# A change to a kernel

A Trainium2 kernel in raw Bass. Each change is traced through the code before it is run; then its result is given, and at the end why.

## The inputs

From the reference program:

~~~python
kernel_name = 'mk_adaln_d1_jaxref_r4_4b7ff3'
_drawn_inputs = setup_inputs
def setup_inputs(seed: int=0):
    np.random.seed(seed)
    _w = jnp.asarray
    def _L0_attn_setup():
        import jax, jax.numpy as jnp
        import numpy as np
        B, S, D = (4, 512, 256)
        key = jax.random.key(seed)
        kx, kq, kk, kv = jax.random.split(key, 4)
        bound = float(np.sqrt(6.0 / (D + D)))
        return {'x': jax.random.normal(kx, (B, S, D), dtype=jnp.float32), 'WQ': jax.random.uniform(kq, (D, D), jnp.float32, -bound, bound), 'WK': jax.random.uniform(kk, (D, D), jnp.float32, -bound, bound), 'WV': jax.random.uniform(kv, (D, D), jnp.float32, -bound, bound)}
    _L0_attn_in = _L0_attn_setup()
    def _L0_ffn_setup():
        import jax, jax.numpy as jnp
        import numpy as np
        D_MODEL = 256
        M = 64
        INNER = 16
        key = jax.random.key(seed)
        ks = jax.random.split(key, 9)
        def init(k, shape, fan_in):
            bound = 1.0 / np.sqrt(fan_in)
            return jax.random.uniform(k, shape, jnp.float32, -bound, bound)
        x = jax.random.normal(ks[0], (16, 1024, D_MODEL), dtype=jnp.float32)
        Win = init(ks[1], (D_MODEL, M), D_MODEL)
        bin_ = init(ks[2], (M,), D_MODEL)
        W1 = init(ks[3], (M, INNER), 1)
        b1 = init(ks[4], (M, INNER), 1)
        W2 = init(ks[5], (M, INNER), INNER)
        b2 = init(ks[6], (M,), INNER)
        Wout = init(ks[7], (M, D_MODEL), M)
        bout = init(ks[8], (D_MODEL,), M)
        return {'x': x, 'Win': Win, 'bin_': bin_, 'W1': W1, 'b1': b1, 'W2': W2, 'b2': b2, 'Wout': Wout, 'bout': bout}
    _L0_ffn_in = _L0_ffn_setup()
    _L0_c = _w((lambda *s: np.random.randn(*s).astype(np.float32) * 0.05)(8, 256))
    _L0_wmod = _w((lambda *s: np.random.randn(*s).astype(np.float32) * 0.05)(256, 6 * 256) * 256 ** (-0.5))
    _d = {'L0_attn_x': _L0_attn_in['x'], 'L0_attn_WQ': _L0_attn_in['WQ'], 'L0_attn_WK': _L0_attn_in['WK'], 'L0_attn_WV': _L0_attn_in['WV'], 'L0_ffn_Win': _L0_ffn_in['Win'], 'L0_ffn_bin_': _L0_ffn_in['bin_'], 'L0_ffn_W1': _L0_ffn_in['W1'], 'L0_ffn_b1': _L0_ffn_in['b1'], 'L0_ffn_W2': _L0_ffn_in['W2'], 'L0_ffn_b2': _L0_ffn_in['b2'], 'L0_ffn_Wout': _L0_ffn_in['Wout'], 'L0_ffn_bout': _L0_ffn_in['bout'], 'L0_c': _L0_c, 'L0_wmod': _L0_wmod}
    _x0 = _d['L0_attn_x']
    _d['L0_attn_x'] = jax.random.normal(jax.random.fold_in(jax.random.key(seed), 1), (8, 512, 256), dtype=_x0.dtype)
    del _x0
    return _d
def setup_inputs(seed=0):
    import zlib
    import numpy as np
    out = dict(_drawn_inputs(seed))
    spreads = {}
    factors = {'L0_ffn_Win': 3.397, 'L0_ffn_bin_': 8.0, 'L0_ffn_W1': 3.351, 'L0_ffn_bout': 3.224}
    for name, (base, spread) in spreads.items():
        noise = np.random.default_rng([zlib.crc32(name.encode()), seed]).standard_normal(out[name].shape)
        drawn = base * np.exp(spread * noise) if base else spread * noise
        out[name] = jnp.asarray(drawn.astype(out[name].dtype))
    for name, factor in factors.items():
        out[name] = (out[name] * factor).astype(out[name].dtype)
    return out
~~~

## The kernel

This version passes the check below. Parts that the changes do not touch are left out, as marked.

~~~python
import concourse.bass as bass
from concourse import mybir
from contextlib import ExitStack
def adaln_layer(nc, x, WQ, WK, WV, Win, bin_, W1, b1, W2, b2, Wout, bout, c, wmod, out):
    fp32, fp32r, bf16 = mybir.dt.float32, mybir.dt.float32r, mybir.dt.bfloat16
    ALU, ACT, AX = mybir.AluOpType, mybir.ActivationFunctionType, mybir.AxisListType
    B, S, D = x.shape
    P = 128
    NT = S // P
    KD = D // P
    M, INNER = W1.shape
    NJ = INNER // 2
    HALF = NT // 2
    SCALE = float(D) ** -0.5
    EPS = 1e-5
    GATE_MIN = 0.25
    MASKED = -1.0e38
    SA, CA, GA, SB, CB, GB = range(6)
    MIN_N = 256
    RING = 8
    ctx = ExitStack()
    with ctx:
        def sb(name, shape, dt=fp32):
            return ctx.enter_context(nc.sbuf_tensor(name, shape, dt))
        def sem(name):
            return ctx.enter_context(nc.semaphore(name))
        def f(ap):
            return ap.bitcast(fp32)
        ident = sb("ident", [P, P])
        ident_bf = sb("ident_bf", [P, P], bf16)
        mask_bf = sb("mask_bf", [P, P], bf16)
        minus_half = sb("minus_half", [P, NT])
        ones2 = sb("ones2", [2, P], fp32r)
# ... lines 34 to 42 left out
        win = sb("win", [P, KD, 2, M])
        wout = sb("wout", [P, D])
        w1c = sb("w1c", [P, NJ])
        b1c = sb("b1c", [P, NJ])
        w2c = sb("w2c", [P, NJ])
        b2c = sb("b2c", [P, 1])
        binc = sb("binc", [P, 1])
        relu_bias = sb("relu_bias", [P, NJ])
# ... lines 51 to 57 left out
        mod = sb("mod", [P, 4, KD, B])
# ... lines 59 to 68 left out
        gates = sb("gates", [P, B, 2, D])
        bout2 = sb("bout2", [2, B, D], fp32r)
        xs = sb("xs", [P, B, NT, D])
        stat = [sb(f"stat{n}", [P, NT, 6]) for n in (1, 2)]
        mv = [sb(f"mv{n}", [P, NT, 2]) for n in (1, 2)]
        veps = [sb(f"veps{n}", [P, NT]) for n in (1, 2)]
        rstd = [sb(f"rstd{n}", [P, NT]) for n in (1, 2)]
        negmean = [sb(f"negmean{n}", [P, NT]) for n in (1, 2)]
        xn = [sb(f"xn{n}", [P, NT, D]) for n in (1, 2)]
        h_full = [sb(f"h_full{n}", [P, KD, S]) for n in (1, 2)]
# ... lines 79 to 85 left out
        den = sb("den", [P, NT])
        rden = sb("rden", [P, NT])
        probs = [sb(f"probs{i}", [P, (i + 1) * P]) for i in range(NT)]
        GROUPS = [[0, 1], [2], [3]]
        pt_hi = [sb(f"pt_hi{g}", [P, sum(i + 1 for i in q), P], fp32r) for g, q in enumerate(GROUPS)]
        pt_lo = [sb(f"pt_lo{g}", [P, sum(i + 1 for i in q), P], fp32r) for g, q in enumerate(GROUPS)]
        NG = len(GROUPS)
        y = sb("y", [P, NT, D])
        ffn = sb("ffn", [P, NT, D])
        relu = [sb(f"relu{k}", [P, S]) for k in range(RING)]
        acc = sb("acc", [P, S])
        wog = sb("wog", [P, D])
        def pt_slot(i, j):
            g = next(n for n, q in enumerate(GROUPS) if i in q)
            return g, sum(k + 1 for k in GROUPS[g] if k < i) + j
        def bank(name):
            return ctx.enter_context(nc.psum_tensor(name, [P, S], fp32))
        A = [bank("A0"), bank("A1")]
        SC = [bank("B0"), bank("B1")]
        C = [bank("C0"), bank("C1")]
        E = [bank("D0"), bank("D1")]
        gate_dram = nc.dram_tensor("gate_scratch", [B, 2 * D], fp32)
        bout_dram = nc.dram_tensor("bout_scratch", [2, B, D], fp32)
# ... lines 109 to 120 left out
        aggr_d = [sem(f"aggr_d{n}") for n in (1, 2)]
        veps_d = [sem(f"veps_d{n}") for n in (1, 2)]
        rstd_p = [sem(f"rstd_p{n}") for n in (1, 2)]
        negmean_d = [sem(f"negmean_d{n}") for n in (1, 2)]
        xn_p = [sem(f"xn_p{n}") for n in (1, 2)]
        xT_pe = [sem(f"xT_pe{n}") for n in (1, 2)]
        h_full_a = [sem(f"h_full_a{n}") for n in (1, 2)]
        h_hi_a, h_lo_d = sem("h_hi_a"), sem("h_lo_d")
        t_pe, t_hi_a, t_lo_d = sem("t_pe"), sem("t_hi_a"), sem("t_lo_d")
        v_pe, v_hi_a, v_lo_d = sem("v_pe"), sem("v_hi_a"), sem("v_lo_d")
        sc_pe, max_d, exp_a = sem("sc_pe"), sem("max_d"), sem("exp_a")
        pt_pe, pt_hi_a, pt_lo_d = sem("pt_pe"), sem("pt_hi_a"), sem("pt_lo_d")
        rden_d, pv_pe, y_d, x2_p = sem("rden_d"), sem("pv_pe"), sem("y_d"), sem("x2_p")
        s_pe, relu_a, acc_d = sem("s_pe"), sem("relu_a"), sem("acc_d")
        wog_p = sem("wog_p")
        o_pe, ffn_a, fin_p, stored = sem("o_pe"), sem("ffn_a"), sem("fin_p"), sem("stored")
        block = ctx.enter_context(nc.Block())
        LAST_LAG = 3
        def steps(step):
            for i in range(-1, B + LAST_LAG):
                step(i, lambda b: 0 <= b < B)
        @block.sync
        def _(sp):
            x_v = x.rearrange("b (i p) d -> p b i d", p=P)
            out_v = out.rearrange("b (i p) d -> p b i d", p=P)
            def load(b):
                sp.dma_start(xs[:, b, :, :], x_v[:, b, :, :]).then_inc(x_in, 16)
            def store(b, h):
                sp.wait_ge(fin_p, 2 * b + h + 1)
                sp.dma_start(out_v[:, b, HALF * h:HALF * (h + 1), :],
                             xs[:, b, HALF * h:HALF * (h + 1), :]).then_inc(stored, 16)
            load(0)
            sp.dma_start(wq[:, :, :], WQ.rearrange("(k p) e -> p k e", p=P)).then_inc(wqk_in, 16)
            sp.dma_start(wk[:, :, :], WK.rearrange("(k p) e -> p k e", p=P)).then_inc(wqk_in, 16)
            sp.dma_start(wv[:, :, :], WV.rearrange("(k p) e -> p k e", p=P)).then_inc(wv_in, 16)
            for r in range(2):
                sp.dma_start(win[:, :, r, :], Win.rearrange("(k p) m -> p k m", p=P)).then_inc(win_in, 16)
            sp.wait_ge(b2_zero, 1)
            for r in range(2):
                q = slice(r * M, (r + 1) * M)
                sp.dma_start(w1c[q, :], W1[:, r * NJ:(r + 1) * NJ]).then_inc(small_in, 16)
                sp.dma_start(b1c[q, :], b1[:, r * NJ:(r + 1) * NJ]).then_inc(small_in, 16)
                sp.dma_start(w2c[q, :], W2[:, r * NJ:(r + 1) * NJ]).then_inc(small_in, 16)
                sp.dma_start(binc[q, :], bin_.rearrange("(m a) -> m a", a=1)).then_inc(small_in, 16)
                sp.dma_start(wout[q, :], Wout[:, :]).then_inc(small_in, 16)
            sp.dma_start(b2c[0:M, :], b2.rearrange("(m a) -> m a", a=1)).then_inc(small_in, 16)
            for b in (1, 2):
                sp.wait_ge(x_in, 16 * b)
                load(b)
            sp.wait_ge(gate_rows, 1)
            sp.dma_start(gate_dram[:, :], gate[:, :, :].rearrange("b n d -> b (n d)")).then_inc(gate_out, 16)
            sp.wait_ge(gate_out, 16)
            sp.dma_start(gates[:, :, :, :].rearrange("p b n d -> p (b n d)"),
                         gate_dram[:, :].rearrange("b n -> (b n)").partition_broadcast(P)).then_inc(gates_in, 16)
            sp.wait_ge(bout_steps, 3)
            sp.dma_start(bout_dram[0, :, :], f(boutg_hi[:, :])).then_inc(bout_out, 16)
            sp.dma_start(bout_dram[1, :, :], f(boutg_lo[:, :])).then_inc(bout_out, 16)
            sp.wait_ge(bout_out, 32)
            sp.dma_start(f(bout2[:, :, :]), bout_dram[:, :, :]).then_inc(bout2_in, 16)
            def step(i, live):
                if live(i + 3):
                    sp.wait_ge(x_in, 16 * (i + 3))
                    load(i + 3)
                if live(i - 3):
                    store(i - 3, 0)
                    store(i - 3, 1)
            steps(lambda i, live: step(i, live) if i >= 0 else None)
            sp.wait_ge(stored, 2 * B * 16)
        @block.gpsimd
        def _(pool):
            pool.memset(b2c[:, :], 0.0).then_inc(b2_zero, 1)
            pool.memset(ident[:, :], 0.0).then_inc(consts, 1)
            pool.memset(mask_bf[:, :], 0.0).then_inc(consts, 1)
            pool.memset(minus_half[:, :], -0.5).then_inc(consts, 1)
            pool.memset(f(ones2[:, :]), 1.0).then_inc(consts, 1)
            pool.memset(ident_bf[:, :], 0.0).then_inc(consts, 1)
            pool.wait_ge(consts, 5)
            for m in (ident, ident_bf):
                pool.affine_select(out=m[:, :], in_=m[:, :], compare_op=ALU.not_equal, fill=1.0, base=0,
                                   pattern=[[-1, P]], channel_multiplier=1).then_inc(consts, 1)
            pool.affine_select(out=mask_bf[:, :], in_=mask_bf[:, :], compare_op=ALU.is_ge, fill=MASKED, base=0,
                               pattern=[[-1, P]], channel_multiplier=1).then_inc(consts, 1)
            def rsqrt(n, b):
                pool.wait_ge(veps_d[n], b + 1)
                if first(b):
                    pool.wait_ge(xn_p[n], NT * b)
                pool.tensor_tensor(rstd[n][:, :], veps[n][:, :], minus_half[:, :], ALU.pow).then_inc(rstd_p[n], 1)
            def normalise(n, b):
                pool.wait_ge(negmean_d[n], b + 1)
                pool.wait_ge(rstd_p[n], b + 1)
                if first(b):
                    pool.wait_ge(xT_pe[n], KD * b)
                for i in range(NT):
                    pool.tensor_scalar(xn[n][:, i, :], xs[:, b, i, :], negmean[n][:, i:i + 1], rstd[n][:, i:i + 1],
                                       ALU.add, ALU.mult).then_inc(xn_p[n], 1)
            def first(b):
                return not (isinstance(b, int) and b == 0)
            def gate_wout(b):
                if not first(b):
                    pool.wait_ge(small_in, 11 * 16)
                    pool.wait_ge(gates_in, 16)
                if first(b):
                    pool.wait_ge(o_pe, 2 * b)
                pool.tensor_tensor(wog[:, :], wout[:, :], gates[:, b, 1, :], ALU.mult).then_inc(wog_p, 1)
            def add_attention(b, h):
                pool.wait_ge(y_d, NT * b + HALF * (h + 1))
                q = slice(HALF * h, HALF * (h + 1))
                pool.tensor_tensor(xs[:, b, q, :], xs[:, b, q, :], y[:, q, :], ALU.add).then_inc(x2_p, 1)
            def finish(b, h):
                pool.wait_ge(ffn_a, 2 * b + h + 1)
                q = slice(HALF * h, HALF * (h + 1))
                pool.tensor_tensor(xs[:, b, q, :], xs[:, b, q, :], ffn[:, q, :], ALU.add).then_inc(fin_p, 1)
            def start_sum(b):
                if not first(b):
                    pool.wait_ge(small_in, 11 * 16)
                pool.wait_ge(relu_a, NJ * b + 1)
                if first(b):
                    pool.wait_ge(o_pe, 2 * b)
                pool.tensor_scalar(acc[:, :], relu[0][:, :], w2c[:, 0:1], b2c[:, 0:1], ALU.mult,
                                   ALU.add).then_inc(acc_d, 1)
            def step(i, live):
                if live(i - 2):
                    add_attention(i - 2, 1)
                if live(i - 3):
                    gate_wout(i - 3)
                if live(i - 2):
                    rsqrt(1, i - 2)
                    normalise(1, i - 2)
                if live(i - 3):
                    finish(i - 3, 0)
                    finish(i - 3, 1)
                if live(i - 1):
                    add_attention(i - 1, 0)
                if live(i - 2):
                    start_sum(i - 2)
                if live(i + 1):
                    rsqrt(0, i + 1)
                    normalise(0, i + 1)
            steps(step)
        @block.scalar
        def _(act):
            act.dma_start(c_sb[:, :], c).then_inc(c_in, 16)
            wm = wmod.rearrange("(k p) (q d) -> p k q d", p=P, d=D)
            act.dma_start(wmod_sb[:, :, SA:CA + 1, :], wm[:, :, SA:CA + 1, :]).then_inc(wmod_in, 16)
            act.dma_start(wmod_sb[:, :, GA:GB + 1, :], wm[:, :, GA:GB + 1, :]).then_inc(wmod2_in, 16)
            act.dma_start(bout_sb[:, :], bout.partition_broadcast(B)).then_inc(bout_in, 16)
            act.wait_ge(cT_sb, 1)
            act.activation(cT_exp[:, :], cT[:, :], ACT.Exp, scale=-1.0).then_inc(c_exped, 1)
            for n, dst in enumerate((wqT, wkT)):
                act.wait_ge(wT_pe, n + 1)
                act.activation(dst[:, :, :], SC[n][:, :].rearrange("p (k d) -> p k d", k=KD), ACT.Copy).then_inc(wT_sb, 1)
            act.wait_ge(m_pe, 1)
            act.activation(m_hi[:, :, :], C[0][:, :].rearrange("p (k d) -> p k d", k=KD), ACT.Copy,
                           scale=SCALE).then_inc(m_hi_sb, 1)
            def modulate(n, b):
                for k in range(KD):
                    act.wait_ge(xT_pe[n], KD * b + k + 1)
                    if n == 0 and first(b) is False and k == 0:
                        act.wait_ge(mod_sb, 1)
                    if n == 1 and first(b) is False and k == 0:
                        act.wait_ge(mod_sb, 2)
                    if first(b) and k == 0:
                        act.wait_ge(h_lo_d if n == 0 else s_pe, (KD if n == 0 else 1) * b)
                    act.activation(h_full[n][:, k, :], (A, E)[n][k][:, :], ACT.Identity,
                                   bias=mod[:, 2 * n, k, b:b + 1],
                                   scale=mod[:, 2 * n + 1, k, b:b + 1]).then_inc(h_full_a[n], 1)
            def first(b):
                return not (isinstance(b, int) and b == 0)
            def round_h(b, k):
                if k == 0 and first(b):
                    act.wait_ge(sc_pe, NT * b)
                    act.wait_ge(v_pe, 2 * b)
                act.wait_ge(h_full_a[0], KD * b + k + 1)
                act.activation(h_hi[:, k, :], h_full[0][:, k, :], ACT.Copy).then_inc(h_hi_a, 1)
            def exps(b, i):
                act.wait_ge(max_d, NT * b + i + 1)
                if first(b):
                    act.wait_ge(pt_pe, NG * b)
                    act.wait_ge(rden_d, b)
                act.activation(probs[i][:, :], SC[i % 2][:, 0:(i + 1) * P], ACT.Exp, bias=negmax[:, i:i + 1],
                               accum_out=den[:, i:i + 1]).then_inc(exp_a, 1)
            def round_pt(b, g):
                n = pt_hi[g].shape[1]
                act.wait_ge(pt_pe, NG * b + g + 1)
                if first(b):
                    act.wait_ge(pv_pe, 2 * b)
                act.activation(pt_hi[g][:, :, :], C[g % 2][:, 0:n * P].rearrange("p (n q) -> p n q", q=P),
                               ACT.Copy).then_inc(pt_hi_a, 1)
            def round_t(b, m):
                act.wait_ge(t_pe, KD * b + m + 1)
                if first(b):
                    act.wait_ge(sc_pe, NT * b)
                act.activation(t_hi[:, m, :], A[m][:, :], ACT.Copy).then_inc(t_hi_a, 1)
            def round_v(b, h):
                act.wait_ge(v_pe, 2 * b + h + 1)
                if first(b):
                    act.wait_ge(pv_pe, 2 * b)
                act.activation(v_hi[:, HALF * h:HALF * (h + 1), :], A[h][:, :].rearrange("p (i d) -> p i d", d=D),
                               ACT.Copy).then_inc(v_hi_a, 1)
            def copy_ffn(b, h):
                act.wait_ge(o_pe, 2 * b + h + 1)
                if first(b):
                    act.wait_ge(fin_p, 2 * (b - 1) + h + 1)
                act.activation(ffn[:, HALF * h:HALF * (h + 1), :], E[1 - h][:, :].rearrange("p (i d) -> p i d", d=D),
                               ACT.Copy).then_inc(ffn_a, 1)
            def relus(b, j):
                if j == 0:
                    act.wait_ge(s_pe, b + 1)
                    if not first(b):
                        act.wait_ge(rbias, 2)
                n = NJ * b + j
                if first(b) or j >= RING:
                    act.wait_ge(acc_d, n - RING + 1)
                act.activation(relu[j % RING][:, :], E[0][:, :], ACT.Relu, bias=relu_bias[:, j:j + 1],
                               scale=w1c[:, j:j + 1]).then_inc(relu_a, 1)
            def step(i, live):
                if live(i - 3):
                    relus(i - 3, 4)
                if live(i - 1):
                    exps(i - 1, 0)
                if live(i - 3):
                    relus(i - 3, 5)
                if live(i - 1):
                    exps(i - 1, 1)
                    round_v(i - 1, 0)
                if live(i - 3):
                    relus(i - 3, 6)
                if live(i - 1):
                    exps(i - 1, 2)
                    round_v(i - 1, 1)
                if live(i - 3):
                    relus(i - 3, 7)
                if live(i - 1):
                    exps(i - 1, 3)
                    round_pt(i - 1, 0)
                    round_pt(i - 1, 1)
                if live(i):
                    modulate(0, i)
                if live(i - 3):
                    copy_ffn(i - 3, 0)
                    copy_ffn(i - 3, 1)
                if live(i):
                    round_h(i, 0)
                    round_h(i, 1)
                if live(i - 1):
                    round_pt(i - 1, 2)
                if live(i - 2):
                    modulate(1, i - 2)
                if live(i):
                    round_t(i, 0)
                if live(i - 2):
                    relus(i - 2, 0)
                    relus(i - 2, 1)
                if live(i):
                    round_t(i, 1)
                if live(i - 2):
                    relus(i - 2, 2)
                    relus(i - 2, 3)
            steps(step)
        @block.tensor
        def _(pe):
            def three(dst, lhs, rhs, parts, inc=None, open_=False):
                n = len(parts)
                for q, part in enumerate(parts):
                    lh, ll, rh, rl = lhs[0](part), lhs[1](part), rhs[0](part), rhs[1](part)
                    pe.matmul(dst, ll, rh, start=(q == 0), stop=False)
                    pe.matmul(dst, lh, rl, start=False, stop=False)
                    mm = pe.matmul(dst, lh, rh, start=False, stop=(q == n - 1 and not open_))
                return mm
            def first(b):
                return not (isinstance(b, int) and b == 0)
            pe.wait_ge(consts, 8)
            pe.wait_ge(c_in, 16)
            for k in range(KD):
                mm = pe.transpose(E[0][:, k * B:(k + 1) * B], c_sb[:, k * P:(k + 1) * P], ident[0:B, 0:B])
            mm.then_inc(cT_pe, 1)
            pe.wait_ge(wqk_in, 32)
            for n, w in enumerate((wq, wk)):
# ... lines 399 to 403 left out
            def make_m():
                pe.wait_ge(wT_sb, 2)
                for d in range(KD):
                    for e in range(KD):
                        mm = pe.matmul(C[0][:, d * D:(d + 1) * D], wqT[:, e, d * P:(d + 1) * P], wkT[:, e, :],
                                       start=(e == 0), stop=(e == KD - 1))
                mm.then_inc(m_pe, 1)
            def modulation(n, qs):
                if n == 1:
# ... lines 413 to 415 left out
                for q, which in enumerate(qs):
                    for k in range(KD):
                        for e in range(KD):
                            col = ((2 * n + q) * KD + k) * B
                            mm = pe.matmul(E[1][:, col:col + B], wmod_sb[:, e, which, k * P:(k + 1) * P],
                                           siluT[:, e, :], start=(e == 0), stop=(e == KD - 1))
                mm.then_inc(mod_pe, 1)
            def transpose_x(n, b):
                pe.wait_ge(xn_p[n], NT * (b + 1))
                if n == 0 and first(b):
                    pe.wait_ge(v_lo_d, 2 * b)
                if n == 1:
                    pe.wait_ge(gate_steps, 3)
                    if first(b):
                        pe.wait_ge(ffn_a, 2 * b)
                for k in range(KD):
                    for i in range(NT):
                        mm = pe.transpose((A, E)[n][k][:, i * P:(i + 1) * P], xn[n][:, i, k * P:(k + 1) * P], ident[:, :])
                    mm.then_inc(xT_pe[n], 1)
            def project_t(b, m):
                if not first(b):
                    pe.wait_ge(m_lo_sb, 1)
                pe.wait_ge(h_lo_d, KD * (b + 1))
                three(A[m][:, :],
                      [lambda k, w=w: w[:, k, m * P:(m + 1) * P] for w in (m_hi, m_lo)],
                      [lambda k, w=w: w[:, k, :] for w in (h_hi, h_lo)], range(KD)).then_inc(t_pe, 1)
            def project_v(b, h):
                if not first(b):
                    pe.wait_ge(w_lo_sb, 1)
                pe.wait_ge(t_lo_d, KD * b + h + 1)
                for n in range(HALF):
                    i = HALF * h + n
                    mm = three(A[h][:, n * D:(n + 1) * D],
                               [lambda k, w=w, i=i: w[:, k, i * P:(i + 1) * P] for w in (h_hi, h_lo)],
                               [lambda k, w=w: w[:, k, :] for w in (wv_hi, wv_lo)], range(KD))
                mm.then_inc(v_pe, 1)
            def scores(b, i):
                if i == 0:
                    pe.wait_ge(t_lo_d, KD * (b + 1))
                if first(b) or i >= 2:
                    pe.wait_ge(exp_a, NT * b + i - 1)
                width = max((i + 1) * P, MIN_N)
                dst = SC[i % 2]
                three(dst[:, 0:width],
                      [lambda k, w=w: w[:, k, i * P:(i + 1) * P] for w in (t_hi, t_lo)],
                      [lambda k, w=w: w[:, k, 0:width] for w in (h_hi, h_lo)], range(KD), open_=True)
                pe.matmul(dst[:, i * P:(i + 1) * P], ident_bf[:, :], mask_bf[:, :], start=False,
                          stop=True).then_inc(sc_pe, 1)
            def transpose_p(b, g):
                pe.wait_ge(exp_a, NT * b + GROUPS[g][-1] + 1)
                if g < 2:
                    if first(b):
                        pe.wait_ge(y_d, NT * b)
                else:
                    pe.wait_ge(pt_lo_d, NG * b + 1)
                for i in GROUPS[g]:
                    for j in range(i + 1):
                        s = pt_slot(i, j)[1]
                        mm = pe.transpose(C[g % 2][:, s * P:(s + 1) * P], probs[i][:, j * P:(j + 1) * P], ident[:, :])
                mm.then_inc(pt_pe, 1)
            def attend(b, h):
                pe.wait_ge(pt_lo_d, NG * b + 2 + h)
                pe.wait_ge(v_lo_d, 2 * b + 1 + h)
                for n in range(HALF):
                    i = HALF * h + n
                    g = pt_slot(i, 0)[0]
                    mm = three(C[1 - h][:, n * D:(n + 1) * D],
                               [lambda j, w=w: w[g][:, pt_slot(i, j)[1], :] for w in (pt_hi, pt_lo)],
                               [lambda j, w=w: w[:, j, :] for w in (v_hi, v_lo)], range(i + 1))
                mm.then_inc(pv_pe, 1)
            def hidden(b):
                if not first(b):
                    pe.wait_ge(win_in, 32)
                pe.wait_ge(h_full_a[1], KD * (b + 1))
                for k in range(KD):
                    mm = pe.matmul(E[0][:, :], win[:, k, :, :].rearrange("p r m -> p (r m)"), h_full[1][:, k, :],
                                   start=(k == 0), stop=(k == KD - 1))
                mm.then_inc(s_pe, 1)
            def output(b, h):
                if h == 0:
                    pe.wait_ge(acc_d, NJ * (b + 1))
                    pe.wait_ge(wog_p, b + 1)
                    if not first(b):
                        pe.wait_ge(bout2_in, 16)
                for n in range(HALF):
                    i = HALF * h + n
                    dst = E[1 - h][:, n * D:(n + 1) * D]
                    pe.matmul(dst, acc[:, i * P:(i + 1) * P], wog[:, :], start=True, stop=False)
                    mm = pe.matmul(dst, ones2[:, :], bout2[:, b, :], start=False, stop=True)
                mm.then_inc(o_pe, 1)
            def set_up_rest():
                pe.wait_ge(wmod2_in, 16)
                modulation(1, (SB, CB))
                modulation(2, (GA, GB))
            def gate_rows_():
                pe.wait_ge(gate_steps, 5)
                for n in range(2):
                    for k in range(KD):
                        mm = pe.transpose(C[1][0:B, n * D + k * P:n * D + (k + 1) * P],
                                          gateT[:, (n * KD + k) * B:(n * KD + k + 1) * B], ident[:, :])
                mm.then_inc(gate_pe, 1)
            def step(i, live):
                if live(i - 1):
                    scores(i - 1, 0)
                    scores(i - 1, 1)
                    project_v(i - 1, 0)
                    scores(i - 1, 2)
                    project_v(i - 1, 1)
                    scores(i - 1, 3)
                    transpose_p(i - 1, 0)
                    transpose_p(i - 1, 1)
                if live(i):
                    transpose_x(0, i)
                if not first(i):
                    set_up_rest()
                if live(i - 3):
                    output(i - 3, 0)
                    output(i - 3, 1)
                if live(i - 1):
                    transpose_p(i - 1, 2)
                    attend(i - 1, 0)
                if live(i - 2):
                    transpose_x(1, i - 2)
                if live(i):
                    project_t(i, 0)
                if not first(i):
                    gate_rows_()
                if live(i - 2):
                    hidden(i - 2)
                if live(i):
                    project_t(i, 1)
                if live(i - 1):
                    attend(i - 1, 1)
            pe.wait_ge(siluT_sb, 1)
            pe.wait_ge(wmod_in, 16)
            modulation(0, (SA, CA))
            make_m()
            def run(i, live):
                if i >= 0:
                    step(i, live)
            steps(run)
        @block.vector
        def _(dve):
            def first(b):
                return not (isinstance(b, int) and b == 0)
            def token_stats(n, b, h):
                if n == 0:
                    dve.wait_ge(x_in, 16 * (b + 1))
                else:
                    dve.wait_ge(x2_p, 2 * b + h + 1)
                if first(b):
                    dve.wait_ge(aggr_d[n], NT * b)
                for i in range(HALF * h, HALF * (h + 1)):
                    dve.bn_stats(stat[n][:, i, :], xs[:, b, i, :]).then_inc(stat_d[n], 1)
            def aggregate(n, b):
                if first(b):
                    dve.wait_ge(veps_d[n], b)
                    dve.wait_ge(negmean_d[n], b)
                for i in range(NT):
                    dve.wait_ge(stat_d[n], NT * b + i + 1)
                    dve.bn_aggr(mv[n][:, i, :], stat[n][:, i, :]).then_inc(aggr_d[n], 1)
                dve.wait_ge(aggr_d[n], NT * (b + 1))
                if first(b):
                    dve.wait_ge(rstd_p[n], b)
                dve.tensor_scalar(veps[n][:, :], mv[n][:, :, 1], EPS, None, ALU.add).then_inc(veps_d[n], 1)
                if first(b):
                    dve.wait_ge(xn_p[n], NT * b)
                dve.tensor_scalar(negmean[n][:, :], mv[n][:, :, 0], -1.0, None, ALU.mult).then_inc(negmean_d[n], 1)
# ... lines 584 to 591 left out
            def low_t(b, m):
                dve.wait_ge(t_hi_a, KD * b + m + 1)
                dve.tensor_tensor(t_lo[:, m, :], A[m][:, :], f(t_hi[:, m, :]), ALU.subtract).then_inc(t_lo_d, 1)
            def low_v(b, h):
                dve.wait_ge(v_hi_a, 2 * b + h + 1)
                q = slice(HALF * h, HALF * (h + 1))
                dve.tensor_tensor(v_lo[:, q, :], A[h][:, :].rearrange("p (i d) -> p i d", d=D), f(v_hi[:, q, :]),
                                  ALU.subtract).then_inc(v_lo_d, 1)
            def row_max(b, i):
                dve.wait_ge(sc_pe, NT * b + i + 1)
                if first(b):
                    dve.wait_ge(exp_a, NT * (b - 1) + i + 1)
                dve.tensor_reduce(negmax[:, i:i + 1], SC[i % 2][:, 0:(i + 1) * P], AX.X, ALU.max,
                                  negate=True).then_inc(max_d, 1)
            def low_pt(b, g):
                n = pt_hi[g].shape[1]
                dve.wait_ge(pt_hi_a, NG * b + g + 1)
                dve.tensor_tensor(pt_lo[g][:, :, :], C[g % 2][:, 0:n * P].rearrange("p (n q) -> p n q", q=P),
                                  f(pt_hi[g][:, :, :]), ALU.subtract).then_inc(pt_lo_d, 1)
            def recip(b):
                dve.wait_ge(exp_a, NT * (b + 1))
                if first(b):
                    dve.wait_ge(y_d, NT * b)
                dve.reciprocal(rden[:, :], den[:, :]).then_inc(rden_d, 1)
            def weigh(b, h):
                if h == 0 and first(b) is False:
                    dve.wait_ge(gates_in, 16)
                dve.wait_ge(rden_d, b + 1)
                dve.wait_ge(pv_pe, 2 * b + h + 1)
                if first(b):
                    dve.wait_ge(x2_p, 2 * b)
                for n in range(HALF):
                    i = HALF * h + n
                    dve.scalar_tensor_tensor(y[:, i, :], C[1 - h][:, n * D:(n + 1) * D], rden[:, i:i + 1],
                                             gates[:, b, 0, :], ALU.mult, ALU.mult).then_inc(y_d, 1)
            def accumulate(b, j):
                n = NJ * b + j
                dve.wait_ge(relu_a, n + 1)
                dve.wait_ge(acc_d, n)
                dve.scalar_tensor_tensor(acc[:, :], relu[j % RING][:, :], w2c[:, j:j + 1], acc[:, :],
                                         ALU.mult, ALU.add).then_inc(acc_d, 1)
            dve.wait_ge(cT_pe, 1)
            dve.tensor_copy(cT[:, :], E[0][:, 0:KD * B]).then_inc(cT_sb, 1)
            dve.wait_ge(c_exped, 1)
            dve.tensor_scalar(cT_den[:, :], cT_exp[:, :], 1.0, None, ALU.add).then_inc(c_steps, 1)
            dve.wait_ge(c_steps, 1)
            dve.reciprocal(cT_sig[:, :], cT_den[:, :]).then_inc(c_steps, 1)
            dve.wait_ge(c_steps, 2)
            dve.tensor_tensor(siluT[:, :, :].rearrange("p k b -> p (k b)"), cT[:, :], cT_sig[:, :],
                              ALU.mult).then_inc(siluT_sb, 1)
            statistics(0, 0)
            def mod_columns(n):
# ... lines 644 to 728 left out
                    accumulate(i - 2, 3)
                if live(i - 1):
                    token_stats(1, i - 1, 0)
            def run(i, live):
                if i == 2:
                    set_up_ffn()
                if i >= 0:
                    step(i, live)
            steps(run)
_IN = ["L0_attn_x", "L0_attn_WQ", "L0_attn_WK", "L0_attn_WV", "L0_ffn_Win", "L0_ffn_bin_", "L0_ffn_W1",
       "L0_ffn_b1", "L0_ffn_W2", "L0_ffn_b2", "L0_ffn_Wout", "L0_ffn_bout", "L0_c", "L0_wmod"]
def kernel(**inputs):
    import numpy as np
    import concourse.bacc as bacc
    from concourse.bass_utils import run_bass_kernel_spmd
    nc = bacc.Bacc("TRN2", target_bir_lowering=False, num_devices=1)
    arrays, args = {}, []
    for name in _IN:
        a = np.ascontiguousarray(inputs[name])
        arrays[name] = a
        args.append(nc.dram_tensor(name, a.shape, mybir.dt.from_np(a.dtype), kind="ExternalInput").ap())
    out = nc.dram_tensor("out", arrays["L0_attn_x"].shape, mybir.dt.float32, kind="ExternalOutput").ap()
    adaln_layer(nc, *args, out)
    return run_bass_kernel_spmd(nc, [arrays], core_ids=[0]).results[0]["out"]
~~~

## The check

Each version is built for the chip and then run in the instruction-level simulator with its race detector on. The run must end, and the outputs must be finite and agree with the reference within bounds. A version can fail by a data race, a semaphore race, a deadlock, NaN or inf, wrong values, a read of memory that it has not written, or a refusal by the build. The simulator fills memory that was never written with NaN and refuses most reads of bytes that still belong to an earlier tile.

## Change 1, to the kernel above

~~~diff
--- before.py
+++ after.py
@@ -17,7 +17,6 @@
     MASKED = -1.0e38
     SA, CA, GA, SB, CB, GB = range(6)
     MIN_N = 256
-    RING = 8
     ctx = ExitStack()
     with ctx:
         def sb(name, shape, dt=fp32):
@@ -92,9 +91,9 @@
         NG = len(GROUPS)
         y = sb("y", [P, NT, D])
         ffn = sb("ffn", [P, NT, D])
-        relu = [sb(f"relu{k}", [P, S]) for k in range(RING)]
-        acc = sb("acc", [P, S])
-        wog = sb("wog", [P, D])
+        relu = [sb(f"relu{k}", [P, S]) for k in range(NJ)]
+        acc = [sb(f"acc{n}", [P, S]) for n in range(2)]
+        wog = [sb(f"wog{n}", [P, D]) for n in range(2)]
         def pt_slot(i, j):
             g = next(n for n, q in enumerate(GROUPS) if i in q)
             return g, sum(k + 1 for k in GROUPS[g] if k < i) + j
@@ -134,10 +133,16 @@
         s_pe, relu_a, acc_d = sem("s_pe"), sem("relu_a"), sem("acc_d")
         wog_p = sem("wog_p")
         o_pe, ffn_a, fin_p, stored = sem("o_pe"), sem("ffn_a"), sem("fin_p"), sem("stored")
+        end_stat, end_aggr, end_var = sem("end_stat"), sem("end_aggr"), sem("end_var")
+        end_rstd, end_xn, end_xT = sem("end_rstd"), sem("end_xn"), sem("end_xT")
+        end_h, end_s, end_relu = sem("end_h"), sem("end_s"), sem("end_relu")
+        end_acc = [sem(f"end_acc{h}") for h in range(2)]
+        end_o, end_fin, end_stored = sem("end_o"), sem("end_fin"), sem("end_stored")
         block = ctx.enter_context(nc.Block())
-        LAST_LAG = 3
+        def expand_bank(b, k):
+            return (A if b == B - 2 else E)[k]
         def steps(step):
-            for i in range(-1, B + LAST_LAG):
+            for i in range(-1, B):
                 step(i, lambda b: 0 <= b < B)
         @block.sync
         def _(sp):
@@ -185,7 +190,14 @@
                     store(i - 3, 0)
                     store(i - 3, 1)
             steps(lambda i, live: step(i, live) if i >= 0 else None)
-            sp.wait_ge(stored, 2 * B * 16)
+            for b in (B - 3, B - 2):
+                store(b, 0)
+                store(b, 1)
+            for i in range(NT):
+                sp.wait_ge(end_fin, i + 1)
+                sp.dma_start(out_v[:, B - 1, i, :], xs[:, B - 1, i, :]).then_inc(end_stored, 16)
+            sp.wait_ge(stored, 2 * (B - 1) * 16)
+            sp.wait_ge(end_stored, NT * 16)
         @block.gpsimd
         def _(pool):
             pool.memset(b2c[:, :], 0.0).then_inc(b2_zero, 1)
@@ -219,9 +231,9 @@
                 if not first(b):
                     pool.wait_ge(small_in, 11 * 16)
                     pool.wait_ge(gates_in, 16)
-                if first(b):
-                    pool.wait_ge(o_pe, 2 * b)
-                pool.tensor_tensor(wog[:, :], wout[:, :], gates[:, b, 1, :], ALU.mult).then_inc(wog_p, 1)
+                if b >= 2:
+                    pool.wait_ge(o_pe, 2 * (b - 1))
+                pool.tensor_tensor(wog[b % 2][:, :], wout[:, :], gates[:, b, 1, :], ALU.mult).then_inc(wog_p, 1)
             def add_attention(b, h):
                 pool.wait_ge(y_d, NT * b + HALF * (h + 1))
                 q = slice(HALF * h, HALF * (h + 1))
@@ -234,9 +246,9 @@
                 if not first(b):
                     pool.wait_ge(small_in, 11 * 16)
                 pool.wait_ge(relu_a, NJ * b + 1)
-                if first(b):
-                    pool.wait_ge(o_pe, 2 * b)
-                pool.tensor_scalar(acc[:, :], relu[0][:, :], w2c[:, 0:1], b2c[:, 0:1], ALU.mult,
+                if b >= 2:
+                    pool.wait_ge(o_pe, 2 * (b - 1))
+                pool.tensor_scalar(acc[b % 2][:, :], relu[0][:, :], w2c[:, 0:1], b2c[:, 0:1], ALU.mult,
                                    ALU.add).then_inc(acc_d, 1)
             def step(i, live):
                 if live(i - 2):
@@ -257,6 +269,42 @@
                     rsqrt(0, i + 1)
                     normalise(0, i + 1)
             steps(step)
+            def end_normalise(h):
+                pool.wait_ge(end_var, 2 * (h + 1))
+                q = slice(HALF * h, HALF * (h + 1))
+                if h == 0:
+                    pool.wait_ge(xn_p[1], NT * (B - 1))
+                pool.tensor_tensor(rstd[1][:, q], veps[1][:, q], minus_half[:, q], ALU.pow).then_inc(end_rstd, 1)
+                pool.wait_ge(end_rstd, h + 1)
+                if h == 0:
+                    pool.wait_ge(xT_pe[1], KD * (B - 1))
+                for i in range(HALF * h, HALF * (h + 1)):
+                    pool.tensor_scalar(xn[1][:, i, :], xs[:, B - 1, i, :], negmean[1][:, i:i + 1], rstd[1][:, i:i + 1],
+                                       ALU.add, ALU.mult).then_inc(end_xn, 1)
+            def end_start_sum(h):
+                pool.wait_ge(end_relu, NJ * h + 1)
+                if h == 0:
+                    pool.wait_ge(o_pe, 2 * (B - 2))
+                q = slice(HALF * P * h, HALF * P * (h + 1))
+                pool.tensor_scalar(acc[(B - 1) % 2][:, q], relu[0][:, q], w2c[:, 0:1], b2c[:, 0:1], ALU.mult,
+                                   ALU.add).then_inc(end_acc[h], 1)
+            add_attention(B - 2, 1)
+            gate_wout(B - 3)
+            rsqrt(1, B - 2)
+            normalise(1, B - 2)
+            gate_wout(B - 2)
+            add_attention(B - 1, 0)
+            start_sum(B - 2)
+            end_normalise(0)
+            add_attention(B - 1, 1)
+            end_normalise(1)
+            finish(B - 3, 0)
+            finish(B - 3, 1)
+            end_start_sum(0)
+            gate_wout(B - 1)
+            finish(B - 2, 0)
+            end_start_sum(1)
+            finish(B - 2, 1)
         @block.scalar
         def _(act):
             act.dma_start(c_sb[:, :], c).then_inc(c_in, 16)
@@ -281,7 +329,7 @@
                         act.wait_ge(mod_sb, 2)
                     if first(b) and k == 0:
                         act.wait_ge(h_lo_d if n == 0 else s_pe, (KD if n == 0 else 1) * b)
-                    act.activation(h_full[n][:, k, :], (A, E)[n][k][:, :], ACT.Identity,
+                    act.activation(h_full[n][:, k, :], (A[k] if n == 0 else expand_bank(b, k))[:, :], ACT.Identity,
                                    bias=mod[:, 2 * n, k, b:b + 1],
                                    scale=mod[:, 2 * n + 1, k, b:b + 1]).then_inc(h_full_a[n], 1)
             def first(b):
@@ -321,17 +369,16 @@
                 act.wait_ge(o_pe, 2 * b + h + 1)
                 if first(b):
                     act.wait_ge(fin_p, 2 * (b - 1) + h + 1)
-                act.activation(ffn[:, HALF * h:HALF * (h + 1), :], E[1 - h][:, :].rearrange("p (i d) -> p i d", d=D),
+                act.activation(ffn[:, HALF * h:HALF * (h + 1), :], expand_bank(b, 1 - h)[:, :].rearrange("p (i d) -> p i d", d=D),
                                ACT.Copy).then_inc(ffn_a, 1)
             def relus(b, j):
                 if j == 0:
                     act.wait_ge(s_pe, b + 1)
                     if not first(b):
                         act.wait_ge(rbias, 2)
-                n = NJ * b + j
-                if first(b) or j >= RING:
-                    act.wait_ge(acc_d, n - RING + 1)
-                act.activation(relu[j % RING][:, :], E[0][:, :], ACT.Relu, bias=relu_bias[:, j:j + 1],
+                if first(b):
+                    act.wait_ge(acc_d, NJ * (b - 1) + j + 1)
+                act.activation(relu[j][:, :], expand_bank(b, 0)[:, :], ACT.Relu, bias=relu_bias[:, j:j + 1],
                                scale=w1c[:, j:j + 1]).then_inc(relu_a, 1)
             def step(i, live):
                 if live(i - 3):
@@ -377,6 +424,46 @@
                     relus(i - 2, 2)
                     relus(i - 2, 3)
             steps(step)
+            def end_modulate(h):
+                act.wait_ge(end_xT, h + 1)
+                if h == 0:
+                    act.wait_ge(s_pe, B - 1)
+                for k in range(KD):
+                    act.activation(h_full[1][:, k, HALF * P * h:HALF * P * (h + 1)],
+                                   C[1 - h][:, k * HALF * P:(k + 1) * HALF * P], ACT.Identity,
+                                   bias=mod[:, 2, k, B - 1:B], scale=mod[:, 3, k, B - 1:B]).then_inc(end_h, 1)
+            def end_relus(h, units):
+                act.wait_ge(end_s, h + 1)
+                q = slice(HALF * P * h, HALF * P * (h + 1))
+                for j in units:
+                    if h == 0:
+                        act.wait_ge(acc_d, NJ * (B - 2) + j + 1)
+                    act.activation(relu[j][:, q], SC[h][:, 0:HALF * P], ACT.Relu, bias=relu_bias[:, j:j + 1],
+                                   scale=w1c[:, j:j + 1]).then_inc(end_relu, 1)
+            for i in range(NT):
+                relus(B - 3, NT + i)
+                exps(B - 1, i)
+                if i > 0 and i < 3:
+                    round_v(B - 1, i - 1)
+            round_pt(B - 1, 0)
+            round_pt(B - 1, 1)
+            modulate(1, B - 2)
+            round_pt(B - 1, 2)
+            for j in range(5):
+                relus(B - 2, j)
+            copy_ffn(B - 3, 0)
+            end_modulate(0)
+            relus(B - 2, 5)
+            copy_ffn(B - 3, 1)
+            end_relus(0, range(0, 2))
+            relus(B - 2, 6)
+            end_modulate(1)
+            relus(B - 2, 7)
+            end_relus(0, range(2, NJ))
+            copy_ffn(B - 2, 0)
+            end_relus(1, range(0, 4))
+            copy_ffn(B - 2, 1)
+            end_relus(1, range(4, NJ))
         @block.tensor
         def _(pe):
             def three(dst, lhs, rhs, parts, inc=None, open_=False):
@@ -426,11 +513,13 @@
                     pe.wait_ge(v_lo_d, 2 * b)
                 if n == 1:
                     pe.wait_ge(gate_steps, 3)
-                    if first(b):
+                    if b == B - 2:
+                        pe.wait_ge(v_lo_d, 2 * B)
+                    elif first(b):
                         pe.wait_ge(ffn_a, 2 * b)
                 for k in range(KD):
                     for i in range(NT):
-                        mm = pe.transpose((A, E)[n][k][:, i * P:(i + 1) * P], xn[n][:, i, k * P:(k + 1) * P], ident[:, :])
+                        mm = pe.transpose((A[k] if n == 0 else expand_bank(b, k))[:, i * P:(i + 1) * P], xn[n][:, i, k * P:(k + 1) * P], ident[:, :])
                     mm.then_inc(xT_pe[n], 1)
             def project_t(b, m):
                 if not first(b):
@@ -488,7 +577,7 @@
                     pe.wait_ge(win_in, 32)
                 pe.wait_ge(h_full_a[1], KD * (b + 1))
                 for k in range(KD):
-                    mm = pe.matmul(E[0][:, :], win[:, k, :, :].rearrange("p r m -> p (r m)"), h_full[1][:, k, :],
+                    mm = pe.matmul(expand_bank(b, 0)[:, :], win[:, k, :, :].rearrange("p r m -> p (r m)"), h_full[1][:, k, :],
                                    start=(k == 0), stop=(k == KD - 1))
                 mm.then_inc(s_pe, 1)
             def output(b, h):
@@ -499,8 +588,8 @@
                         pe.wait_ge(bout2_in, 16)
                 for n in range(HALF):
                     i = HALF * h + n
-                    dst = E[1 - h][:, n * D:(n + 1) * D]
-                    pe.matmul(dst, acc[:, i * P:(i + 1) * P], wog[:, :], start=True, stop=False)
+                    dst = expand_bank(b, 1 - h)[:, n * D:(n + 1) * D]
+                    pe.matmul(dst, acc[b % 2][:, i * P:(i + 1) * P], wog[b % 2][:, :], start=True, stop=False)
                     mm = pe.matmul(dst, ones2[:, :], bout2[:, b, :], start=False, stop=True)
                 mm.then_inc(o_pe, 1)
             def set_up_rest():
@@ -554,6 +643,53 @@
                 if i >= 0:
                     step(i, live)
             steps(run)
+            def end_transpose_x(h):
+                pe.wait_ge(end_xn, HALF * (h + 1))
+                pe.wait_ge(y_d, NT * (B - 1) + HALF * (h + 1))
+                for k in range(KD):
+                    for n in range(HALF):
+                        at = (k * HALF + n) * P
+                        mm = pe.transpose(C[1 - h][:, at:at + P], xn[1][:, HALF * h + n, k * P:(k + 1) * P], ident[:, :])
+                mm.then_inc(end_xT, 1)
+            def end_hidden(h):
+                pe.wait_ge(exp_a, NT * B)
+                pe.wait_ge(end_h, KD * (h + 1))
+                for k in range(KD):
+                    mm = pe.matmul(SC[h][:, 0:HALF * P], win[:, k, :, :].rearrange("p r m -> p (r m)"),
+                                   h_full[1][:, k, HALF * P * h:HALF * P * (h + 1)], start=(k == 0), stop=(k == KD - 1))
+                mm.then_inc(end_s, 1)
+            def end_output(h):
+                pe.wait_ge(end_acc[h], NJ)
+                pe.wait_ge(wog_p, B)
+                pe.wait_ge(ffn_a, 2 * (B - 2))
+                for n in range(HALF):
+                    i = HALF * h + n
+                    dst = E[1 - h][:, n * D:(n + 1) * D]
+                    pe.matmul(dst, acc[(B - 1) % 2][:, i * P:(i + 1) * P], wog[(B - 1) % 2][:, :], start=True, stop=False)
+                    pe.matmul(dst, ones2[:, :], bout2[:, B - 1, :], start=False, stop=True).then_inc(end_o, 1)
+            scores(B - 1, 0)
+            scores(B - 1, 1)
+            project_v(B - 1, 0)
+            scores(B - 1, 2)
+            project_v(B - 1, 1)
+            scores(B - 1, 3)
+            transpose_p(B - 1, 0)
+            transpose_p(B - 1, 1)
+            transpose_x(1, B - 2)
+            transpose_p(B - 1, 2)
+            attend(B - 1, 0)
+            hidden(B - 2)
+            attend(B - 1, 1)
+            output(B - 3, 0)
+            end_transpose_x(0)
+            output(B - 3, 1)
+            end_hidden(0)
+            end_transpose_x(1)
+            end_hidden(1)
+            output(B - 2, 0)
+            output(B - 2, 1)
+            end_output(0)
+            end_output(1)
         @block.vector
         def _(dve):
             def first(b):
@@ -628,7 +764,7 @@
                 n = NJ * b + j
                 dve.wait_ge(relu_a, n + 1)
                 dve.wait_ge(acc_d, n)
-                dve.scalar_tensor_tensor(acc[:, :], relu[j % RING][:, :], w2c[:, j:j + 1], acc[:, :],
+                dve.scalar_tensor_tensor(acc[b % 2][:, :], relu[j][:, :], w2c[:, j:j + 1], acc[b % 2][:, :],
                                          ALU.mult, ALU.add).then_inc(acc_d, 1)
             dve.wait_ge(cT_pe, 1)
             dve.tensor_copy(cT[:, :], E[0][:, 0:KD * B]).then_inc(cT_sb, 1)
@@ -735,6 +871,73 @@
                 if i >= 0:
                     step(i, live)
             steps(run)
+            def end_aggregate(h):
+                dve.wait_ge(x2_p, 2 * (B - 1) + h + 1)
+                if h == 0:
+                    dve.wait_ge(aggr_d[1], NT * (B - 1))
+                q = slice(HALF * h, HALF * (h + 1))
+                for i in range(HALF * h, HALF * (h + 1)):
+                    dve.bn_stats(stat[1][:, i, :], xs[:, B - 1, i, :]).then_inc(end_stat, 1)
+                if h == 0:
+                    dve.wait_ge(veps_d[1], B - 1)
+                    dve.wait_ge(negmean_d[1], B - 1)
+                for i in range(HALF * h, HALF * (h + 1)):
+                    dve.wait_ge(end_stat, i + 1)
+                    dve.bn_aggr(mv[1][:, i, :], stat[1][:, i, :]).then_inc(end_aggr, 1)
+                dve.wait_ge(end_aggr, HALF * (h + 1))
+                if h == 0:
+                    dve.wait_ge(xn_p[1], NT * (B - 1))
+                dve.tensor_scalar(veps[1][:, q], mv[1][:, q, 1], EPS, None, ALU.add).then_inc(end_var, 1)
+                dve.tensor_scalar(negmean[1][:, q], mv[1][:, q, 0], -1.0, None, ALU.mult).then_inc(end_var, 1)
+            def end_accumulate(h, j):
+                q = slice(HALF * P * h, HALF * P * (h + 1))
+                a = acc[(B - 1) % 2][:, q]
+                dve.wait_ge(end_relu, NJ * h + j + 1)
+                dve.wait_ge(end_acc[h], j)
+                dve.scalar_tensor_tensor(a, relu[j][:, q], w2c[:, j:j + 1], a, ALU.mult, ALU.add).then_inc(end_acc[h], 1)
+            def end_finish(i):
+                h, n = i // HALF, i % HALF
+                dve.wait_ge(end_o, i + 1)
+                dve.tensor_tensor(xs[:, B - 1, i, :], E[1 - h][:, n * D:(n + 1) * D], xs[:, B - 1, i, :],
+                                  ALU.add).then_inc(end_fin, 1)
+            weigh(B - 2, 1)
+            row_max(B - 1, 0)
+            row_max(B - 1, 1)
+            accumulate(B - 3, 4)
+            token_stats(1, B - 2, 1)
+            low_v(B - 1, 0)
+            row_max(B - 1, 2)
+            aggregate(1, B - 2)
+            accumulate(B - 3, 5)
+            low_v(B - 1, 1)
+            row_max(B - 1, 3)
+            accumulate(B - 3, 6)
+            recip(B - 1)
+            low_pt(B - 1, 0)
+            low_pt(B - 1, 1)
+            accumulate(B - 3, 7)
+            weigh(B - 1, 0)
+            low_pt(B - 1, 2)
+            end_aggregate(0)
+            for j in range(1, 4):
+                accumulate(B - 2, j)
+            weigh(B - 1, 1)
+            accumulate(B - 2, 4)
+            end_aggregate(1)
+            for j in range(5, NJ):
+                accumulate(B - 2, j)
+            for j in range(1, NJ):
+                end_accumulate(0, j)
+            for j in range(1, 3):
+                end_accumulate(1, j)
+            end_finish(0)
+            for j in range(3, 6):
+                end_accumulate(1, j)
+            end_finish(1)
+            for j in range(6, NJ):
+                end_accumulate(1, j)
+            end_finish(2)
+            end_finish(3)
 _IN = ["L0_attn_x", "L0_attn_WQ", "L0_attn_WK", "L0_attn_WV", "L0_ffn_Win", "L0_ffn_bin_", "L0_ffn_W1",
        "L0_ffn_b1", "L0_ffn_W2", "L0_ffn_b2", "L0_ffn_Wout", "L0_ffn_bout", "L0_c", "L0_wmod"]
 def kernel(**inputs):
~~~

### Trace

1. The hunks, in order (B=8, NT=4, KD=2, NJ=8, HALF=2, NG=3).
- `RING` goes; `relu` keeps 8 buffers, indexed by j; `acc` and `wog` become two buffers each, 3 KiB more per partition.
- 14 new semaphores `end_*`.
- `expand_bank(b,k)` gives `A[k]` for b=6, else `E[k]`; the loops end at i=7.
- SP: stores of batches 5 and 6, then four stores of batch 7 behind `end_fin`.
- Pool: `gate_wout` and `start_sum` use `b % 2` and wait `o_pe >= 2*(b-1)`; new tail.
- ACT: `modulate`, `copy_ffn`, `relus` use `expand_bank`; new tail reads C and SC.
- PE: `transpose_x`, `hidden`, `output` use `expand_bank`; new tail writes C, SC, E.
- DVE: `accumulate` uses `acc[b % 2]`; new tail with `end_aggregate`, `end_accumulate`, `end_finish`.

2. The DVE `step` and `statistics` are partly left out; their order is not assumed.

3. Loop body. The old relu wait was `n - RING + 1` = 8b+j-7; the new one is 8(b-1)+j+1, the same number. For b=0, `j >= RING` never held. `start_sum(b)` overwrites `acc[b % 2]`, last read by `output(b-2)`, which ends at `o_pe` = 2(b-2)+2 = 2(b-1). That is the wait. Is `acc_d` still counted in order without `o_pe >= 2b`? `start_sum(b)` follows `finish(b-1,1)` on Pool, which waited `ffn_a >= 2b`, so `output(b-1)` and all `acc_d` increments up to 8b came first. Inside the loop this closes.

4. The same question in the tail, for `start_sum(6)`. Pool order is `gate_wout(6)`, `add_attention(7,0)`, `start_sum(6)`, with `finish(5,·)` moved later. Its waits are `relu_a >= 49` and `o_pe >= 10` (output of batch 4). Is `accumulate(5,7)`, the 48th increment, ordered ahead? `add_attention(7,0)` waits `y_d >= 30`, raised by `weigh(7,0)`, which DVE issues after `accumulate(5,7)`. That `accumulate` waited `acc_d >= 47` before it started. So increment 48 comes from an earlier DVE instruction than the `y_d` increment that Pool waited on. The Trainium skill, "PSUM — Partial Sum Buffer", calls the VectorE queue strict FIFO; it does not state completion order, so a small doubt stays. `output(5,0)` waits `acc_d >= 48` and relies on this.

5. Banks A for batch 6. `transpose_x(1,6)` writes A0, A1 after `v_lo_d >= 16`, the second `low_v(7,·)`, itself after `v_hi_a`; earlier readers are done. `hidden(6)` writes A0 after `h_full_a[1] >= 14`. `output(6,0)` waits `acc_d >= 56`, which follows `relus(6,7)`, the last reader of A0, and writes A1; `output(6,1)` writes A0 while `copy_ffn(6,0)` reads A1. Different banks. `output(5,·)` writes E1, E0 after `acc_d >= 48`, hence after `relus(5,7)` read E0.

6. Banks C. `end_transpose_x(0)` writes C1 after `y_d >= 30`, the `weigh(7,0)` reads of C1; h=1 writes C0 after `y_d >= 32`. `attend(7,1)` writes C0 after `pt_lo_d >= 24`. Columns: at = (k*2+n)*128, so k owns 256k to 256k+255, which `end_modulate` reads after `end_xT >= h+1`. Indices agree.

7. `h_full[1]`: `end_modulate(0)` waits `s_pe >= 7`, raised by `hidden(6)`. `end_hidden(h)` waits `end_h >= 2(h+1)`. It writes SC[h] after `exp_a >= 32`; `row_max` reads precede each exp through `max_d`. `end_relus(h)` reads SC[h] after `end_s >= h+1`; `end_hidden(1)` writes the other bank.

8. `relu` halves. `end_relus(0,j)` waits `acc_d >= 49+j`: j=0 is `start_sum(6)`, j=7 is 56, `accumulate(6,7)`. h=1 writes the other columns later on ACT, after those same waits. `end_relu` counts 1 to 8 for h=0, then 9 to 16, matching `NJ*h+j+1`. `relus(6,6)` writes `relu[6]` after `acc_d >= 47`, disjoint from `relu[0..1]`.

9. `acc[1]` and `wog[1]`. `end_start_sum(0)` waits `o_pe >= 12`, the end of `output(5,1)`. `gate_wout(7)` waits `o_pe >= 12` too. `gate_wout(6)` waits 10, `gate_wout(5)` waits 8. `wog_p` reaches 8 in batch order. `end_acc[h]` takes 1 from Pool and 7 chained from DVE, giving `NJ`.

10. Statistics. `end_aggregate(0)` overwrites `veps[1][:, 0:2]`, read by `rsqrt(1,6)`. The `rstd_p` wait is absent, but `xn_p[1] >= 28` comes from `normalise(1,6)`, which waited `rstd_p[1] >= 7`; ordered through that chain. `end_normalise` waits `end_var >= 2(h+1)`, `end_rstd`, and `xT_pe[1] >= 14` before rewriting `xn[1]`. `xs[:,7]` halves were written by `add_attention(7,h)`, ordered through `x2_p >= 15+h`. `add_attention(7,0)` and `weigh(7,·)` keep `x2_p >= 14`, met by `add_attention(6,1)`.

11. Deadlock check in the tail. PE `transpose_x(1,6)` needs `xn_p[1] >= 28`, from `aggregate(1,6)`, which precedes `low_v(7,1)` on DVE and needs only Pool's first op. `weigh(7,0)` needs `attend(7,0)`, waiting `pt_lo_d >= 23`, raised before it. `end_aggregate(0)` needs `add_attention(7,0)`, free after `weigh(7,0)`. ACT `copy_ffn(5,0)` needs `output(5,0)`, behind `attend(7,1)`, which needs `low_pt(7,2)`, issued before. `end_modulate(1)` needs `end_normalise(1)`, from `end_aggregate(1)`, behind `accumulate(6,4)`, whose relu came earlier. `copy_ffn(6,0)` needs `fin_p >= 11` and `output(6,0)`, both reachable. No cycle.

12. The last outputs. `end_output(0)` writes E1 after `ffn_a >= 12`, the `copy_ffn(5,·)` reads. It loops n=0,1 into one bank: `dst = E[1 - h][:, n * D:(n + 1) * D]`, and now every n carries `.then_inc(end_o, 1)`; the old `output` incremented `o_pe` once, after both. `end_finish(0)` waits `end_o >= 1` and reads `E[1][:, 0:256]` on DVE. Is that read ordered with the n=1 matmuls into `E[1][:, 256:512]`? The n=1 pair has no wait between it and n=0, and it raises `end_o` to 2. DVE waits before `end_finish(0)`: `end_accumulate(1,1)` and `(1,2)` wait `end_relu` and `end_acc[1]`, from ACT and Pool. Those chains reach PE through `end_s >= 2` and, for `end_start_sum(1)` after `finish(6,0)`, `o_pe >= 13`; both precede `end_output(0)`. Nothing reaches the second `end_o` increment. E1 is one [128, 512] fp32 bank, and both accesses span all 128 partitions. The Trainium skill, "PSUM — Partial Sum Buffer", states that a TensorE write and a VectorE read in one bank and quadrant collide even at disjoint columns, and says to guard by bank.

13. The same holds at the end: `end_output(1)` waits `end_acc[1] >= 8`, DVE then sits at `end_finish(2)` waiting `end_o >= 3`, and it starts reading `E[0][:, 0:256]` just as the n=1 matmuls write `E[0][:, 256:512]`. Here the overlap in time is close to certain. Each read has one PSUM input, which is legal. The `start=True` of n=1 clears bits only, so n=0's data stays.

14. SP: `fin_p` reaches 14 for `store(6,1)`; `stored` totals 14×16 = 224 = 2·7·16; `end_stored` totals 64.

15. Weighing. No build refusal or cycle appears. The `acc_d` order of step 4 is a possible semaphore concern met earlier, but a wait chain covers it. The unordered PE write and DVE read in bank E1 (step 12), repeated in E0 (step 13), stand on every schedule. The forecast is a PSUM bank conflict reported as a data race at `end_finish(0)` or `end_finish(2)`; a pass would need the detector to track bytes only.

Verdict before the run: it fails with a data race (chance of passing: 22 in 100).

### Result

The version failed with a data race.

~~~text
PsumBankConflict: PSUM bank conflict (core 0): DVE READ(D1) and the earlier PE WRITE(D1) both use PSUM bank 7, partitions 0-31, and nothing orders them: the earlier instruction is PE instruction #1079 and engine DVE is only synchronized with PE instructions through #1078.
Prior Instruction I-2322 :  PE Matmult out=[dt.float32@D1_set+256:[[512, 128], [1, 256]]] in=[dt.float32@wog1_set:[[256, 128], [1, 256]], dt.float32@acc1_set+128:[[512, 128], [1, 128]]] start_tensor_calc=True stop_tensor_calc=False tile_size=(128, 128) tile_position=(0, 0) 
Current Instruction I-3244 : DVE TensorTensor wait:S[end_o]>=1 out=[dt.float32@xs_set+7168:[[8192, 128], [1, 256]]] in=[dt.float32@D1_set:[[512, 128], [1, 256]], dt.float32@xs_set+7168:[[8192, 128], [1, 256]]] op=AluOpType.add  update:S[end_fin]++1
~~~

## Trying a fix

Steps 12 and 13 found it. I-3244 is `end_finish(0)` reading D1, `E[1]`, after `end_o` >= 1; PE #1079, I-2322, is the n=1 matmul writing D1 from column 256. Both tiles of a bank must precede its first read, in D0 likewise.

~~~diff
--- before.py
+++ after.py
@@ -898,5 +898,5 @@
             def end_finish(i):
                 h, n = i // HALF, i % HALF
-                dve.wait_ge(end_o, i + 1)
+                dve.wait_ge(end_o, HALF * (h + 1))
                 dve.tensor_tensor(xs[:, B - 1, i, :], E[1 - h][:, n * D:(n + 1) * D], xs[:, B - 1, i, :],
                                   ALU.add).then_inc(end_fin, 1)
~~~

The waits become 2, 2, 4 and 4, so each bank has taken all its matmuls before DVE reads it. PE reaches count 2 without any later DVE instruction, and `end_output(1)` needs only sums issued before `end_finish(2)`, so no cycle arises. Stores per tile stay. The remaining risk is a second fault in the long tail or in left-out DVE lines, hidden by the early stop; the printed bank and count chains show none. Chance of passing: 88 in 100.

The patched version passed the check.

The run confirms that both reported accesses are now ordered; it was not run on a chip. The wait cures the fault for `end_finish(0)` and, by the same line, for `end_finish(2)`, though no run reported the latter. It gives up the overlap of tile 0's or 2's add with the next tile's matmuls. The forecast's "needs only sums" is false: `end_output(1)` also waits `wog_p` >= 8 and `ffn_a` >= 12. `end_output(0)` has passed both waits by then, so there is still no cycle.

## Why change 1 failed

The rule, in the message and in the Trainium skill, "PSUM — Partial Sum Buffer": two engines in one bank and quadrant must be ordered, even at disjoint columns. That page reports an error status and wrong reads on trn2, so a chip is harmed whenever the two overlap. The older `output` puts its two tiles in one bank too, but increments `o_pe` once, after both.

The trace in hindsight. Step 12 decided it and named the reported pair: the `end_finish(0)` read against the n=1 write. The result settles step 15's choice in favour of `end_finish(0)`.

Step 10 is false in "`add_attention(7,0)` and `weigh(7,·)` keep `x2_p >= 14`": only `weigh` waits that; `add_attention(7,0)` waits `y_d >= 30` and raises `x2_p` to 15.

Step 4's `acc_d` lines stand unchanged in the patched version and drew no report in the simulator; the chip is not settled by that. Steps 10 and 11 took DVE loop counts from the left-out `step`.

To carry over. When a change moves a matmul's semaphore increment from once per PSUM bank to once per tile, check whether the released reader shares a bank and quadrant with any TensorE write that nothing orders against it. Disjoint columns do not separate them.
